# A change to a kernel

A Trainium2 kernel in raw Bass. Each change is traced through the code before it is run; then its result is given, and at the end why.

## The inputs

The reference program's inputs, by name, type and shape:

~~~text
L0_attn_a_x: float32 [4, 1024, 128]
L0_attn_a_Wqkv: float32 [128, 384]
L0_attn_a_bqkv: float32 [384]
L0_attn_a_Wout: float32 [128, 128]
L0_attn_a_bout: float32 [128]
L0_attn_b_Wqkv_w: float32 [384, 128]
L0_attn_b_Wqkv_b: float32 [384]
L0_attn_b_out_w: float32 [128, 128]
L0_attn_b_out_b: float32 [128]
L0_attn_b_distance_decay: float32 [1]
L0_ffn_norm_w: float32 [128]
L0_ffn_w_macro: float32 [4, 128]
L0_ffn_w_micro: float32 [4, 2, 128]
L0_ffn_w1: float32 [8, 256, 128]
L0_ffn_w2: float32 [8, 128, 256]
L1_attn_a_W_qkvb: float32 [3088, 128]
L1_attn_a_W_o: float32 [128, 1024]
L1_attn_a_ln_g: float32 [128]
L1_attn_a_ln_b: float32 [128]
L1_ffn_base_w: float32 [128, 128]
L1_ffn_base_b: float32 [128]
L1_ffn_lora_A: float32 [128, 8]
L1_ffn_lora_B: float32 [8, 8, 128]
L1_ffn_router_w: float32 [8, 128]
L1_ffn_router_b: float32 [8]
~~~

## The kernel

This version passes the check below. Parts that the changes do not touch are left out, as marked.

~~~python
import math
from contextlib import ExitStack
import concourse.bass as bass
from concourse import mybir
ALU = mybir.AluOpType
ACT = mybir.ActivationFunctionType
F32 = mybir.dt.float32
BF16 = mybir.dt.bfloat16
I32 = mybir.dt.int32
AX = mybir.AxisListType.X
P = 128
D = 128
BATCH, SEQ = 4, 1024
TOK = BATCH * SEQ
TILES = TOK // P
TPB = SEQ // P
HEADS, HD = 16, 8
LN_EPS = 1e-5
CHUNK = 512
BANK = 512
# ... lines 21 to 24 left out
    def sb(self, name, shape, dt=F32):
        return self.stack.enter_context(self.nc.sbuf_tensor(name, shape, dt))
    def ps(self, name, shape):
        return self.stack.enter_context(self.nc.psum_tensor(name, shape, F32))
    def sem(self, name):
        return self.nc.alloc_semaphore(name)
def counter(engine, sem, base=0):
    count = [0]
    def link(ins):
        count[0] += 1
        ins.then_inc(sem, 1)
        engine.wait_ge(sem, base + count[0])
    link.count = count
    return link
def over(ap, n):
    return ap.unsqueeze(len(ap.shape)).to_broadcast(list(ap.shape) + [n])
def over_mid(ap, n):
    return ap.unsqueeze(1).to_broadcast([ap.shape[0], n, ap.shape[1]])
def layer_norm(nc, tag, X, XN, XT, ident, gain=None, shift=None, residual=None,
               beside=None):
    beside = beside or {}
    GROUP = 8
    STEPS = TILES // GROUP
    with ExitStack() as stack:
        k = Kit(nc, stack)
        square = k.sb(f"{tag}_square", [P, GROUP, D])
        neg_mean = k.sb(f"{tag}_neg_mean", [P, TILES])
        var = k.sb(f"{tag}_var", [P, TILES])
        std = k.sb(f"{tag}_std", [P, TILES])
        rstd = k.sb(f"{tag}_rstd", [P, TILES])
        eps = k.sb(f"{tag}_eps", [P, 1])
        turned_ps = k.ps(f"{tag}_turned_ps", [P, 2, GROUP, P])
        step_done = k.sem(f"{tag}_step_done")
        mean_ready = k.sem(f"{tag}_mean_ready")
        squared = k.sem(f"{tag}_squared")
        std_ready = k.sem(f"{tag}_std_ready")
        normed = k.sem(f"{tag}_normed")
        turned = k.sem(f"{tag}_turned")
        copied = k.sem(f"{tag}_copied")
        block = stack.enter_context(nc.Block())
        cut = [slice(GROUP * s, GROUP * (s + 1)) for s in range(STEPS)]
# ... lines 66 to 69 left out
            def normalise_step(s):
                dve.wait_ge(std_ready, s + 1)
                link(dve.reciprocal(rstd[:, cut[s]], std[:, cut[s]]))
                for t in range(GROUP * s, GROUP * (s + 1)):
                    scaled = dve.tensor_scalar(XN[:, t, :], X[:, t, :], neg_mean[:, t:t + 1], rstd[:, t:t + 1],
                                               ALU.add, ALU.mult)
                if gain is not None:
                    c = cut[s]
                    link(scaled)
                    link(dve.tensor_tensor(XN[:, c, :], XN[:, c, :], over_mid(gain, GROUP), ALU.mult))
                    scaled = dve.tensor_tensor(XN[:, c, :], XN[:, c, :], over_mid(shift, GROUP), ALU.add)
                scaled.then_inc(normed, 1)
# ... lines 82 to 109 left out
            def _(sp):
                beside["sync"](sp)
        if "gpsimd" in beside or residual is not None:
            @block.gpsimd
            def _(pool):
                if "gpsimd" in beside:
                    beside["gpsimd"](pool)
                if residual is not None:
                    for s, c in enumerate(cut):
                        pool.wait_ge(normed, s + 1)
                        pool.tensor_tensor(residual[:, c, :], residual[:, c, :], XN[:, c, :], ALU.add)
        if XT is not None:
            @block.tensor
            def _(pe):
                for s in range(STEPS):
                    pe.wait_ge(normed, s + 1)
                    if s >= 2:
                        pe.wait_ge(copied, s - 1)
                    for t in range(GROUP):
                        last = pe.transpose(turned_ps[:, s % 2, t, :], XN[:, GROUP * s + t, :], ident)
                    last.then_inc(turned, 1)
# ... lines 131 to 134 left out
VW = 32
# ... lines 136 to 150 left out
        projected = kk.sem(f"{tag}_projected")
        biased = kk.sem(f"{tag}_biased")
        squared = kk.sem(f"{tag}_squared")
# ... lines 154 to 162 left out
        block = stack.enter_context(nc.Block())
# ... lines 164 to 242 left out
        def _(pool):
            for u in range(UNITS):
                b = u % RING
                pool.wait_ge(part2, u + 1)
                pool.tensor_tensor(parts[:, b, 2, :], rest[:, b, :], parts[:, b, 1, :],
                                   ALU.subtract).then_inc(part3, 1)
        @block.sync
        def _(sp):
            for u in range(UNITS):
                c, w = divmod(u, 2)
                sp.wait_ge(part3, u + 1)
                sp.dma_start(parts_dram[w].rearrange("s f t -> f s t")[:, :, c * CHUNK:(c + 1) * CHUNK],
                             parts[:, u % RING, :, :]).then_inc(stored[u % RING], 16)
            for b in range(RING):
                sp.wait_ge(stored[b], 16 * (UNITS // RING))
# ... lines 258 to 280 left out
        top = k.sb(f"{tag}_top", [1, 1])
        row_ps = k.ps(f"{tag}_row_ps", [1, P])
        step_done = k.sem(f"{tag}_step_done")
# ... lines 284 to 286 left out
            def _(dve):
                link = counter(dve, step_done)
                link(dve.tensor_reduce(longest[:, :], longest2[:, :], AX, ALU.max))
                dve.wait_ge(row_done, 1)
                groups = row_ps[:, :].rearrange("o (a w h) -> o w h a", a=2, w=2)
                link(dve.tensor_reduce(of_head[:, :, :], groups, AX, ALU.max))
                link(dve.tensor_tensor(bound[:, :], of_head[:, 0, :], of_head[:, 1, :], ALU.mult))
                link(dve.tensor_reduce(top[:, :], bound[:, :], AX, ALU.max))
                dve.tensor_scalar(wide[:, :], top[:, :], safe ** 2, None, ALU.is_gt)
            @block.tensor
            def _(pe):
                pe.wait_ge(step_done, 1)
                pe.matmul(row_ps[:, :], longest[:, :], ident, start=True, stop=True).then_inc(row_done, 1)
# ... lines 300 to 318 left out
        t_ps = k.ps(f"{tag}_t_ps", [P, 2, 4, P])
# ... lines 320 to 329 left out
        exped = k.sem(f"{tag}_exped")
        turned = k.sem(f"{tag}_turned")
# ... lines 332 to 335 left out
        o_turned = k.sem(f"{tag}_o_turned")
        inverted = k.sem(f"{tag}_inverted")
        normed = k.sem(f"{tag}_normed")
        block = stack.enter_context(nc.Block())
        LOADS = 2 * len(Q_PARTS)
        @block.sync
        def _(sp):
            with sp.Fori(0, HEADS // GH) as hg:
                with sp.Fori(0, BATCH // 2) as bp:
                    for half in range(2):
                        sp.wait_ge(group_done, hg * 4 + bp * 2 + (half + 1))
                        for rows, which, order in ((q_rows, 0, Q_PARTS), (k_rows, 1, K_PARTS)):
                            for n, part in enumerate(order):
                                src = parts_dram[which, part].rearrange("(h e) t -> e h t", e=HD)
                                sp.dma_start(
                                    rows[n * HD:(n + 1) * HD, half, :, :],
                                    src[:, bass.ds(hg * GH, GH), bass.ds(bp * (2 * SEQ) + half * SEQ, SEQ)],
                                ).then_inc(loaded[half], 16)
# ... lines 354 to 394 left out
                        def turn(n):
                            pe.wait_ge(exped, g * UNITS + (n + 1))
                            for side in range(2):
                                if n >= 1:
                                    pe.wait_ge((left_out, right_out)[side], g * UNITS + n)
                                for t in range(4):
                                    kt = 4 * side + t
                                    last = pe.transpose(t_ps[:, side, t, :],
                                                        probs[:, n % RING, kt * P:(kt + 1) * P], ident)
                                last.then_inc(turned, 1)
# ... lines 405 to 441 left out
                dve.sem_inc(tables["free"], 1)
# ... lines 443 to 486 left out
                    dve.sem_inc(tables["free"], 1)
# ... lines 488 to 514 left out
def attend_transposed(nc, tag, V, operands, parts_dram, out_t, shift_dram=None, table=None, slopes=None,
# ... lines 516 to 523 left out
    with ExitStack() as stack:
# ... lines 525 to 532 left out
        exped = k.sem(f"{tag}_exped")
        summed = k.sem(f"{tag}_summed")
        o_out = k.sem(f"{tag}_o_out")
        block = stack.enter_context(nc.Block())
# ... lines 537 to 561 left out
        def _(pool):
            with pool.Fori(0, HEADS // GH) as hg:
                with pool.Fori(0, BATCH // 2) as bp:
                    for half in range(2):
# ... lines 566 to 569 left out
                        if by_pool:
                            for J in range(JT):
# ... lines 572 to 574 left out
                                first, at = probs[:, J % 2, 0, :], SEQ - P - J * P
# ... lines 576 to 707 left out
def normalise(nc, tag, out_t, out_all, ident, residual=None):
    NH = HEADS // GH
    with ExitStack() as stack:
        k = Kit(nc, stack)
        inv = k.sb(f"{tag}_inv", [P, TILES, HEADS])
        t_ps = k.ps(f"{tag}_t_ps", [P, 4, NH, P])
        turned = k.sem(f"{tag}_turned")
        inverted = k.sem(f"{tag}_inverted")
        normed = k.sem(f"{tag}_normed")
        block = stack.enter_context(nc.Block())
        @block.tensor
        def _(pe):
            for t in range(TILES):
                b, qt = divmod(t, TPB)
                if t >= 4:
                    pe.wait_ge(normed, t - 3)
                for hg in range(NH):
                    last = pe.transpose(t_ps[:, t % 4, hg, :], out_t[:, hg * BATCH + b, qt * P:(qt + 1) * P], ident)
                last.then_inc(turned, 1)
        if residual is not None:
            @block.gpsimd
            def _(pool):
                for t in range(TILES):
                    pool.wait_ge(normed, t + 1)
                    pool.tensor_tensor(residual[:, t, :], residual[:, t, :], out_all[:, t, :], ALU.add)
        @block.vector
        def _(dve):
            for t in range(TILES):
                heads = t_ps[:, t % 4, :, :].rearrange("p g (h e) -> p (g h) e", e=VW)
                dve.wait_ge(turned, t + 1)
                dve.reciprocal(inv[:, t, :], heads[:, :, HD]).then_inc(inverted, 1)
                dve.wait_ge(inverted, t + 1)
                dve.tensor_tensor(out_all[:, t, :].rearrange("p (h e) -> p h e", e=HD), heads[:, :, 0:HD],
                                  over(inv[:, t, :], HD), ALU.mult).then_inc(normed, 1)
def project_out(nc, tag, out_all, w_out, b_out, X, ident):
    with ExitStack() as stack:
        k = Kit(nc, stack)
        out_t = k.sb(f"{tag}_out_t", [P, 2, 4, P])
        t_ps = k.ps(f"{tag}_t_ps", [P, 2, 4, P])
        y_ps = k.ps(f"{tag}_y_ps", [P, 2, 4, D])
        turned = k.sem(f"{tag}_turned")
        copied = k.sem(f"{tag}_copied")
        projected = k.sem(f"{tag}_projected")
        biased = k.sem(f"{tag}_biased")
        added = k.sem(f"{tag}_added")
        block = stack.enter_context(nc.Block())
        STEPS = TILES // 4
        @block.tensor
        def _(pe):
            def turn(s):
                if s >= 2:
                    pe.wait_ge(copied, s - 1)
                for t in range(4):
                    last = pe.transpose(t_ps[:, s % 2, t, :], out_all[:, 4 * s + t, :], ident)
                last.then_inc(turned, 1)
# ... lines 763 to 773 left out
        def _(act):
            for s in range(STEPS):
                act.wait_ge(turned, s + 1)
                if s >= 2:
                    act.wait_ge(projected, s - 1)
                act.copy(out_t[:, s % 2, :, :], t_ps[:, s % 2, :, :]).then_inc(copied, 1)
        @block.vector
        def _(dve):
            for s in range(STEPS):
                x = X[:, 4 * s:4 * s + 4, :]
                dve.tensor_tensor(x, x, over_mid(b_out, 4), ALU.add).then_inc(biased, 1)
                dve.wait_ge(projected, s + 1)
                dve.wait_ge(biased, s + 1)
                dve.tensor_tensor(x, x, y_ps[:, s % 2, :, :], ALU.add).then_inc(added, 1)
# ... lines 788 to 800 left out
def attention_layer(nc, tag, X, w, ident, parts_dram, head_of, fetch, attend_all, gpsimd, scalar, safe):
    with ExitStack() as stack:
        k = Kit(nc, stack)
        XN = k.sb(f"{tag}_XN", [P, TILES, D])
# ... lines 805 to 811 left out
        with ExitStack() as inner:
            XT = Kit(nc, inner).sb(f"{tag}_XT", [P, TOK])
            layer_norm(nc, f"{tag}_ln", X, XN, XT, ident,
                       beside={"sync": fetch, "gpsimd": clear_too, "scalar": scalar})
# ... lines 816 to 831 left out
        free = k.sem(f"{tag}_table_free")
# ... lines 833 to 882 left out
def centred_attention(nc, tag, X, ident, parts_dram, shift_dram, head_of):
    with ExitStack() as stack:
        k = Kit(nc, stack)
        XN = k.sb(f"{tag}_XN", [P, TILES, D])
        operands = Operands(tag, k)
        with ExitStack() as inner:
            XT = Kit(nc, inner).sb(f"{tag}_XT", [P, TOK])
# ... lines 890 to 894 left out
def centre_and_split(nc, tag, XT, parts_dram, shift_dram, head_of):
    with ExitStack() as stack:
# ... lines 897 to 904 left out
        shift = k.sb(f"{tag}_shift", [HEADS, TOK], BF16)
        norm_ps = k.ps(f"{tag}_norm_ps", [HEADS, TOK])
        step_done = k.sem(f"{tag}_step_done")
# ... lines 908 to 913 left out
        squared = k.sem(f"{tag}_squared")
# ... lines 915 to 917 left out
        block = stack.enter_context(nc.Block())
        cut = [slice(b * SEQ, (b + 1) * SEQ) for b in range(BATCH)]
# ... lines 920 to 941 left out
        def _(pe):
            for n in range(TOK // BANK):
                pe.wait_ge(squared, n // (SEQ // BANK) + 1)
                pe.matmul(norm_ps[:, n * BANK:(n + 1) * BANK], head_of, squares[:, n * BANK:(n + 1) * BANK],
                          start=True, stop=True).then_inc(norm2_done, 1)
        @block.scalar
        def _(act):
            for b, c in enumerate(cut):
                act.wait_ge(centred, b + 1)
                act.copy(parts[:, 0, c], XT[:, c]).then_inc(part1, 1)
                act.activation(squares[:, c], XT[:, c], ACT.Square).then_inc(squared, 1)
            for b, c in enumerate(cut):
                act.wait_ge(rest1, b + 1)
                act.copy(parts[:, 1, c], rest[:, c]).then_inc(part2, 1)
            for b, c in enumerate(cut):
                act.wait_ge(norm2_done, (b + 1) * (SEQ // BANK))
                act.activation(norm[:, c], norm_ps[:, c], ACT.Sqrt).then_inc(norm_done, 1)
                act.copy(norm2[:, c], norm_ps[:, c]).then_inc(norm_done, 1)
        @block.sync
        def _(sp):
            for b, c in enumerate(cut):
                sp.wait_ge(part3, b + 1)
                sp.dma_start(parts_dram[0].rearrange("s f t -> f s t")[:, :, c], parts[:, :, c]).then_inc(stored, 16)
            for b, c in enumerate(cut):
                sp.wait_ge(shift_done, b + 1)
                sp.dma_start(shift_dram[:, c], shift[:, c]).then_inc(stored, 16)
            sp.wait_ge(stored, 16 * 2 * BATCH)
GROUPS, PER_GROUP = 4, 2
# ... lines 970 to 973 left out
GATES = GROUPS + EXPERTS
# ... lines 975 to 977 left out
CT = CHUNK // P
CHUNKS = TOK // CHUNK
def mixture(nc, tag, X, Z, w, ident, fetch):
    UP_BANKS = 2
    NC = LOOPS * CHUNKS
    with ExitStack() as stack:
# ... lines 984 to 986 left out
        std = k.sb(f"{tag}_std", [P, CT])
        eps = k.sb(f"{tag}_eps", [P, 2])
        square = k.sb(f"{tag}_square", [P, CT, D])
        neg_mean = k.sb(f"{tag}_neg_mean", [P, CT])
        var = k.sb(f"{tag}_var", [P, CT])
# ... lines 992 to 994 left out
        logits = k.sb(f"{tag}_logits", [P, CT, GATES])
        exps = k.sb(f"{tag}_exps", [P, CT, GATES])
        top = k.sb(f"{tag}_top", [P, CT, 1 + GROUPS])
# ... lines 998 to 1009 left out
        turned_ps = k.ps(f"{tag}_turned_ps", [P, CT, P])
# ... lines 1011 to 1015 left out
        std_ready = k.sem(f"{tag}_std_ready")
        normed = k.sem(f"{tag}_normed")
        turned = k.sem(f"{tag}_turned")
# ... lines 1019 to 1021 left out
        shifted = k.sem(f"{tag}_shifted")
        exped = k.sem(f"{tag}_exped")
# ... lines 1024 to 1029 left out
        mean_ready = k.sem(f"{tag}_mean_ready")
        squared = k.sem(f"{tag}_squared")
# ... lines 1032 to 1036 left out
        weights_in = k.sem(f"{tag}_weights_in")
        block = stack.enter_context(nc.Block())
# ... lines 1039 to 1048 left out
        def _(sp):
            fetch(sp)
            sp.sem_inc(weights_in, 1)
        @block.gpsimd
        def _(pool):
            pool.memset(w["before"], 0.0).then_inc(before_set, 1)
            pool.wait_ge(before_set, 1)
            for g in range(1, GROUPS):
                pool.memset(w["before"][:, g, 0:g], 1.0).then_inc(before_set, 1)
            with pool.Fori(0, CHUNKS) as m:
                pool.wait_ge(z_added, m * CT + (LOOPS * TILES + CT))
                x = X[:, bass.ds(m * CT, CT), :]
                pool.tensor_tensor(x, x, Z[:, bass.ds(m * CT + LOOPS * TILES, CT), :], ALU.add)
        @block.tensor
        def _(pe):
            pe.sem_inc(down_done, CT)
            def turn(m):
                pe.wait_ge(normed, m + 1)
                pe.wait_ge(zt_out, m + 1)
                for t in range(CT):
                    last = pe.transpose(turned_ps[:, t, :], scratch[:, t, :], ident)
                last.then_inc(turned, 1)
            def gates(m, half):
# ... lines 1072 to 1102 left out
        def _(act):
# ... lines 1104 to 1114 left out
            def prepare(m, half, more):
# ... lines 1116 to 1120 left out
                act.activation(ZT[:, half, :], turned_ps[:, :, :].rearrange("p t q -> p (t q)"), ACT.Copy,
                               scale=w["norm"]).then_inc(zt_out, 1)
                act.wait_ge(shifted, m + 1)
                act.activation(exps[:, :, :], logits[:, :, :], ACT.Exp).then_inc(exped, 1)
# ... lines 1125 to 1134 left out
            act.wait_ge(weights_in, 1)
# ... lines 1136 to 1138 left out
        def _(dve):
            LINKS = 29
            dve.sem_inc(down_out, 2)
            dve.sem_inc(logits_out, 1)
            dve.sem_inc(z_added, TILES)
            dve.memset(eps[:, 0:1], RMS_EPS).then_inc(chain, 1)
            dve.memset(eps[:, 1:2], LN_EPS).then_inc(chain, 1)
# ... lines 1146 to 1148 left out
            def means_of_x(m):
                x = X[:, bass.ds(m * CT, CT), :]
                dve.tensor_reduce(neg_mean[:, :], x, AX, ALU.add).then_inc(mean_step, 1)
                dve.wait_ge(mean_step, m + 1)
                dve.tensor_scalar(neg_mean[:, :], neg_mean[:, :], -1.0 / D, None, ALU.mult).then_inc(mean_ready, 1)
            def layer_norm_of_x(m):
                dve.wait_ge(ln_std_ready, m + 1)
                dve.reciprocal(ln_std[:, :], ln_std[:, :]).then_inc(inverted, 1)
# ... lines 1157 to 1162 left out
            def mean_square(m, link):
                dve.wait_ge(z_added, m * CT + CT)
                link(dve.tensor_tensor(scratch[:, :, :], chunk_rows(m), chunk_rows(m), ALU.mult))
                dve.tensor_reduce(ms[:, :], scratch[:, :, :], AX, ALU.add).then_inc(ms_ready, 1)
            def normalised(m, link):
                dve.wait_ge(std_ready, m + 1)
                link(dve.reciprocal(std[:, :], std[:, :]))
                dve.tensor_tensor(scratch[:, :, :], chunk_rows(m), over(std[:, :], D), ALU.mult).then_inc(normed, 1)
            def shifted_logits(m, link):
# ... lines 1172 to 1180 left out
                dve.tensor_tensor(fine, fine, over(top[:, :, 1:], PER_GROUP), ALU.subtract).then_inc(shifted, 1)
            def gate_weights(m, half, link):
                dve.wait_ge(exped, m + 1)
# ... lines 1184 to 1213 left out
            def mix(n, half, t):
# ... lines 1215 to 1219 left out
                dve.tensor_reduce(mixed[:, :], weighted[:, :, :].rearrange("p e d -> p d e"), AX,
                                  ALU.add).then_inc(summed, 1)
                dve.wait_ge(summed, tile + 1)
                now, then = (Z[:, bass.ds(at, 1), :].rearrange("p o d -> p (o d)") for at in (tile, tile + TILES))
                dve.tensor_tensor(then, now, mixed[:, :], ALU.add).then_inc(z_added, 1)
# ... lines 1225 to 1258 left out
        w["before"] = k.sb(f"{tag}_before", [P, GROUPS, GROUPS])[:, :, :]
        mixture(nc, f"{tag}_mix", X, Z[:, :, :], w, ident, fetch)
STEPS = BATCH
FH, FD = 16, 64
FW = FH * FD
# ... lines 1264 to 1286 left out
def dots(nc, tag, HT, w, kk, kq, sums, ident):
# ... lines 1288 to 1292 left out
    GROUP_ROWS = 2 * FH
    PRODUCTS = ([("kk", 1, 0), ("kq", 0, 0), ("kq", 1, 0), ("kq", 1, 1)]
# ... lines 1295 to 1298 left out
    def place(kind, t):
        at = [i for i, p in enumerate(PRODUCTS) if p[:2] == (kind, t)]
        return at[0], len(at)
    with ExitStack() as stack:
# ... lines 1303 to 1311 left out
        projected = k.sem(f"{tag}_projected")
# ... lines 1313 to 1319 left out
        turned = k.sem(f"{tag}_turned")
        turned_out = k.sem(f"{tag}_turned_out")
        block = stack.enter_context(nc.Block())
        @block.tensor
        def _(pe):
            pe.sem_inc(reduced, 2 * BURSTS)
            pe.wait_ge(ones_set, 5)
            def project(B, c, u):
                pe.wait_ge(vec_out, (B * FT8 + c) * UNITS + (u + 1))
                at = (FW if u < STEPS else 0) + c * P
                pe.matmul(vec_ps[:, u % SLOTS, :], w["qkv"][:, at:at + P],
                          HT[:, bass.ds(B * CHUNK + (u % STEPS) * SEQ, CHUNK)], start=True,
                          stop=True).then_inc(projected, 1)
# ... lines 1333 to 1347 left out
            with pe.Fori(0, TPB // CT) as B:
# ... lines 1349 to 1359 left out
                for bank in range(BANKS):
# ... lines 1361 to 1364 left out
                    last.then_inc(turned, 1)
        @block.scalar
        def _(act):
            with act.Fori(0, TPB // CT) as B:
                for c in range(FT8):
                    for u in range(UNITS):
                        n = (B * FT8 + c) * UNITS + (u + 1)
                        act.wait_ge(projected, n)
                        act.wait_ge(vec_out, n)
                        act.activation(low[:, u % SLOTS, :], vec_ps[:, u % SLOTS, :], ACT.Relu,
                                       scale=-1.0).then_inc(negated, 1)
                        act.wait_ge(negated, n)
                        act.activation(low[:, u % SLOTS, :], low[:, u % SLOTS, :], ACT.Exp,
                                       scale=-1.0).then_inc(low_done, 1)
                for bank in range(BANKS):
                    act.wait_ge(reduced, (B * FT8 + (FT8 - 1)) * BURSTS + (2 * bank + 2 + 2 * BURSTS))
                    act.copy(summed_sb[:, bank, :], sum_ps[:, bank, :]).then_inc(sums_out, 1)
        def multiply(engine, c, kind, t):
            at, n = place(kind, t)
# ... lines 1384 to 1403 left out
        def _(dve):
            dve.sem_inc(vec_out, SLOTS)
            dve.sem_inc(turned_out, 1)
            def take(B, c, u):
# ... lines 1408 to 1411 left out
                dve.scalar_tensor_tensor(out=vecs[:, c % 2, u, :], in0=vec_ps[:, u % SLOTS, :], scalar=0.0,
                                         in1=low[:, u % SLOTS, :], op0=ALU.max, op1=ALU.add).then_inc(vec_out, 1)
# ... lines 1414 to 1416 left out
            with dve.Fori(0, TPB // CT) as B:
# ... lines 1418 to 1424 left out
                for bank in range(BANKS):
                    dve.wait_ge(turned, B * BANKS + (bank + 1))
                    rows = vec_ps[:, bank, :].rearrange("p (t r) -> p t r", r=P)
                    for a in range(8 * bank, 8 * (bank + 1)):
# ... lines 1429 to 1433 left out
                        at = GROUP_ROWS * (a % 4) + FH * (a // 4 % 2)
                        last = dve.tensor_copy(dst[:, bass.ds(B * CT, CT), :], rows[:, :, at:at + FH])
                    last.then_inc(turned_out, 1)
def combine_values(nc, tag, H, HT, w, kk, kq, sums, ident):
    with ExitStack() as stack:
# ... lines 1439 to 1451 left out
        turned_ps = k.ps(f"{tag}_turned_ps", [P, FW // P, P])
        y_ps = k.ps(f"{tag}_y_ps", [P, 2, BANK])
# ... lines 1454 to 1459 left out
        projected = k.sem(f"{tag}_projected")
# ... lines 1461 to 1465 left out
        turned = k.sem(f"{tag}_turned")
        copied = k.sem(f"{tag}_copied")
        attended = k.sem(f"{tag}_attended")
        added = k.sem(f"{tag}_added")
        block = stack.enter_context(nc.Block())
        @block.tensor
        def _(pe):
            pe.sem_inc(turned, 2)
            pe.sem_inc(attended, 2)
            def project(b, half, s):
                pe.wait_ge(v_out, b * STEPS + (s + 1))
                for c in range(FW // BANK):
                    at = 2 * FW + c * BANK
                    last = pe.matmul(v_ps[:, s % 2, c * BANK:(c + 1) * BANK], ht[:, half, s, :],
                                     w["qkv"][:, at:at + BANK], start=True, stop=True)
                last.then_inc(projected, 1)
            def tile(b, half, final):
                if not final:
                    pe.wait_ge(ht_set, b + 2)
                for t in range(STEPS):
                    n = b * STEPS + (t + 1)
                    pe.wait_ge(mixed_done, n + STEPS)
                    pe.wait_ge(copied, n)
                    for c in range(FW // P):
                        last = pe.transpose(turned_ps[:, c, :], mixed[:, t % 2, c * P:(c + 1) * P], ident)
                    last.then_inc(turned, 1)
                    if not final:
                        project(b + 1, 1 - half, t)
                    pe.wait_ge(copied, n + 1)
                    pe.wait_ge(added, n)
                    for c in range(FW // P):
                        last = pe.matmul(y_ps[:, t % 2, 0:D], mixed_t[:, t % 2, c, :], w["out"][:, c, :],
                                         start=(c == 0), stop=(c == FW // P - 1))
                    last.then_inc(attended, 1)
            for t in range(TILES):
# ... lines 1501 to 1512 left out
        def _(act):
            act.sem_inc(v_out, 2)
            act.sem_inc(copied, 1)
            def take_value(b, half, s):
                act.wait_ge(projected, b * STEPS + (s + 1))
                act.copy(v[:, half, s, :], v_ps[:, s % 2, :]).then_inc(v_out, 1)
            def tile(b, half, final):
                if not final:
                    stage_tokens(act, HT, ht[:, 1 - half, :, :], b + 1).then_inc(ht_set, 1)
                for t in range(STEPS):
                    n = b * STEPS + (t + 1)
                    act.wait_ge(turned, n + 2)
                    act.wait_ge(attended, n)
                    act.copy(mixed_t[:, t % 2, :, :], turned_ps[:, :, :]).then_inc(copied, 1)
# ... lines 1527 to 1531 left out
            act.activation(beta[:, :, :, :].rearrange("p s b h -> p (s b) h"), beta_ps[:, :, :], ACT.Exp,
                           scale=-1.0).then_inc(beta_exp, 1)
# ... lines 1534 to 1541 left out
        def of_tile(b, t, n):
            return over(one(coef[:, t, 0:n, bass.ds(b, 1), :]), FD)
        @block.gpsimd
        def _(pool):
            pool.wait_ge(coef_done, 1)
            with pool.Fori(0, TPB // 2) as i:
                for half in range(2):
                    b = i * 2 + half
                    for t, prod in ((1, prod1), (2, prod2)):
                        pool.wait_ge(v_out, b * STEPS + (t + 3))
                        pool.tensor_tensor(heads(prod[:, half, :, :]), heads(v[:, half, 0:t + 1, :]),
                                           of_tile(b, t, t + 1), ALU.mult).then_inc(scaled, 1)
        @block.vector
        def _(dve):
            dve.sem_inc(mixed_done, STEPS)
            dve.sem_inc(added, 2)
            link = counter(dve, chain)
            link(dve.reciprocal(sums[:, :, :, :, :], sums[:, :, :, :, :]))
            inv_k, inv_q = sums[:, 0, :, :, :], sums[:, 1, :, :, :]
            link(dve.tensor_scalar(inv_q, inv_q, FD ** -0.5, None, ALU.mult))
            for t in range(STEPS):
                for table, inv, n in ((kk, inv_k, t), (kq, inv_q, t + 1)):
                    if n:
                        row = table[:, t, 0:n, :, :]
                        link(dve.tensor_tensor(row, row, inv_k[:, 0:n, :, :], ALU.mult))
                        link(dve.tensor_tensor(row, row, inv[:, t:t + 1, :, :].to_broadcast([P, n, TPB, FH]), ALU.mult))
            dve.wait_ge(beta_exp, 1)
            link(dve.tensor_scalar(beta[:, :, :, :], beta[:, :, :, :], 1.0, None, ALU.add))
            link(dve.reciprocal(beta[:, :, :, :], beta[:, :, :, :]))
            def by(table, t, s):
                return table[:, t, s:s + 1, :, :].to_broadcast([P, s + 1, TPB, FH])
            for t in range(STEPS):
# ... lines 1574 to 1576 left out
                for s in range(t):
                    link(dve.tensor_tensor(term[:, 0:s + 1, :, :], lower[:, s, 0:s + 1, :, :], by(kk, t, s), ALU.mult))
                    link(dve.tensor_tensor(lower[:, t, 0:s + 1, :, :], lower[:, t, 0:s + 1, :, :],
                                           term[:, 0:s + 1, :, :], ALU.subtract))
                if t:
                    link(dve.tensor_tensor(lower[:, t, 0:t, :, :], lower[:, t, 0:t, :, :],
                                           beta[:, t:t + 1, :, :].to_broadcast([P, t, TPB, FH]), ALU.mult))
            for t in range(STEPS):
                for s in range(t, -1, -1):
                    dst = coef[:, t, 0:s + 1, :, :] if s == t else term[:, 0:s + 1, :, :]
                    link(dve.tensor_tensor(dst, lower[:, s, 0:s + 1, :, :], by(kq, t, s), ALU.mult))
                    if s < t:
                        link(dve.tensor_tensor(coef[:, t, 0:s + 1, :, :], coef[:, t, 0:s + 1, :, :],
                                               term[:, 0:s + 1, :, :], ALU.add))
            dve.sem_inc(coef_done, 1)
            def add_output(b, t):
                dve.wait_ge(attended, b * STEPS + (t + 3))
                h = H[:, bass.ds(t * TPB + b, 1), :].rearrange("p o d -> p (o d)")
                dve.tensor_tensor(h, h, y_ps[:, t % 2, 0:D], ALU.add).then_inc(added, 1)
            def tile(b, half, first):
                def room(t):
                    dve.wait_ge(turned, b * STEPS + (t + 1))
                dve.wait_ge(v_out, b * STEPS + 3)
                room(0)
                dve.tensor_tensor(heads(mixed[:, 0:1, :]), heads(v[:, half, 0:1, :]), of_tile(b, 0, 1),
                                  ALU.mult).then_inc(mixed_done, 1)
                if not first:
                    add_output(b - 1, STEPS - 1)
                dve.wait_ge(v_out, b * STEPS + (STEPS + 2))
                dve.tensor_tensor(heads(prod3[:, :, :]), heads(v[:, half, :, :]), of_tile(b, 3, 4),
                                  ALU.mult).then_inc(scaled3, 1)
                dve.wait_ge(scaled, b * 2 + 1)
                room(1)
                dve.tensor_tensor(mixed[:, 1, :], prod1[:, half, 0, :], prod1[:, half, 1, :], ALU.add).then_inc(mixed_done, 1)
                add_output(b, 0)
                dve.wait_ge(scaled3, b + 1)
                dve.tensor_tensor(prod3[:, 0:2, :], prod3[:, 0:2, :], prod3[:, 2:4, :], ALU.add).then_inc(summing, 1)
                dve.wait_ge(scaled, b * 2 + 2)
                dve.tensor_tensor(prod2[:, half, 0, :], prod2[:, half, 0, :], prod2[:, half, 1, :], ALU.add).then_inc(summing, 1)
                dve.wait_ge(summing, b * 2 + 2)
                room(2)
                dve.tensor_tensor(mixed[:, 0, :], prod2[:, half, 0, :], prod2[:, half, 2, :], ALU.add).then_inc(mixed_done, 1)
                add_output(b, 1)
                room(3)
                dve.tensor_tensor(mixed[:, 1, :], prod3[:, 0, :], prod3[:, 1, :], ALU.add).then_inc(mixed_done, 1)
                add_output(b, 2)
            dve.wait_ge(coef_done, 1)
            tile(0, 0, True)
            with dve.Fori(0, TPB // 2 - 1) as i:
                tile(i * 2 + 1, 1, False)
                tile(i * 2 + 2, 0, False)
            tile(TPB - 1, 1, False)
            add_output(TPB - 1, STEPS - 1)
LE, LR = 8, 8
LORA_SCALE = 16 / LR
# ... lines 1632 to 1715 stand in the diff
    "m": {"norm": [P, 1], "gates": [P, GATES], "w1": [P, EXPERTS * F], "w2": [P, FT, D]},
    "f": {"qkv": [P, 3 * FW + FH], "out": [P, FW // P, D], "ln_g": [D], "ln_b": [D]},
    "l": {"lora": [P, D + LE + LR], "lora_b": [LE * LR, D], "router_b": [LE], "base_b": [D]},
}
def weights(tag, k, dram, names):
    loaded = k.sem(f"{tag}_loaded")
    tiles = {n: k.sb(f"{tag}_{n}", shape if len(shape) > 1 else [P] + shape) for n, shape in names.items()}
    tiles = {n: (t[:, :, :] if len(names[n]) == 3 else t[:, :]) for n, t in tiles.items()}
    def fetch(sp):
        for n, shape in names.items():
            src = dram[f"{tag[0]}_{n}"]
            if len(shape) == 1:
                src = src.partition_broadcast(P)
            sp.dma_start(tiles[n], src).then_inc(loaded, 16)
        sp.wait_ge(loaded, 16 * len(names))
    return tiles, fetch
def build(nc, t, out, stages=8, first=0):
    with ExitStack() as stack:
        k = Kit(nc, stack)
        X = k.sb("X", [P, TILES, D])
        ident = k.sb("ident", [P, P])
        parts_dram = nc.dram_tensor("qk_parts", [2, 3, D, TOK], BF16, kind="Internal").ap()
        shift_dram = nc.dram_tensor("shift", [HEADS, TOK], BF16, kind="Internal").ap()
        read = k.sem("x_read")
        ident_set = k.sem("ident_set")
        head_of = k.sb("head_of", [P, VW])
        head_of_set = k.sem("head_of_set")
        x_dram = t["x"].rearrange("b (t p) d -> p (b t) d", p=P)
        with nc.Block() as block:
            @block.sync
            def _(sp):
                sp.dma_start(X[:, :, :], x_dram).then_inc(read, 16)
                sp.wait_ge(read, 16)
            @block.gpsimd
            def _(pool):
                pool.memset(ident[:, :], 0.0).then_inc(ident_set, 1)
                pool.wait_ge(ident_set, 1)
                pool.affine_select(out=ident[:, :], in_=ident[:, :], compare_op=ALU.not_equal, fill=1.0,
                                   base=0, pattern=[[-1, P]], channel_multiplier=1).then_inc(ident_set, 1)
                pool.memset(head_of[:, :], 1.0).then_inc(head_of_set, 1)
                pool.wait_ge(head_of_set, 1)
                pool.affine_select(out=head_of[:, :], in_=head_of[:, :], compare_op=ALU.is_ge, fill=0.0,
                                   base=0, pattern=[[-HD, VW]], channel_multiplier=1).then_inc(head_of_set, 1)
                pool.wait_ge(head_of_set, 2)
                pool.affine_select(out=head_of[:, :], in_=head_of[:, :], compare_op=ALU.is_ge, fill=0.0,
                                   base=HD - 1, pattern=[[HD, VW]], channel_multiplier=-1).then_inc(head_of_set, 1)
# ... lines 1762 to 1766 left out
        todo = [("a", lambda w, fetch: alibi_attention(nc, "a", X, w, idn, parts, head, fetch)),
                ("m0", lambda w, fetch: moe_ffn(nc, "m0", X, w, idn, fetch)),
                ("b", lambda w, fetch: decay_attention(nc, "b", X, w, idn, parts, head, fetch)),
                ("m1", lambda w, fetch: moe_ffn(nc, "m1", X, w, idn, fetch)),
                ("f", lambda w, fetch: fast_weights(nc, "f", X, w, idn, fetch)),
                ("l0", lambda w, fetch: lora_ffn(nc, "l0", X, w, idn, fetch)),
                ("c", lambda: centred_attention(nc, "c", X, idn, parts, shift_dram, head[:, 0:HEADS])),
                ("l1", lambda w, fetch: lora_ffn(nc, "l1", X, w, idn, fetch))]
# ... lines 1775 to 1778 left out
        with nc.Block() as block:
            @block.sync
            def _(sp):
                sp.dma_start(out.rearrange("b (t p) d -> p (b t) d", p=P), X[:, :, :]).then_inc(written, 16)
                sp.wait_ge(written, 16)
def layout(i):
# ... lines 1785 to 1788 left out
    for tag, name, wqkv, bqkv, wout, bout in (
            ("a", "L0_attn_a", "Wqkv", "bqkv", "Wout", "bout"),
            ("b", "L0_attn_b", "Wqkv_w", "Wqkv_b", "out_w", "out_b")):
        turn = (lambda m: m) if tag == "a" else (lambda m: c(m.T))
        b = np.asarray(i[f"{name}_{bqkv}"])
        out |= {f"{tag}_qkv": turn(np.asarray(i[f"{name}_{wqkv}"])), f"{tag}_out": turn(np.asarray(i[f"{name}_{wout}"])),
# ... lines 1795 to 1808 left out
    out["l_lora_b"] = np.asarray(i["L1_ffn_lora_B"]).reshape(LE * LR, D)
# ... lines 1810 to 1823 left out
~~~

## The check

Each version is built for the chip and then run in the instruction-level simulator with its race detector on. The run must end, and the outputs must be finite and agree with the reference within bounds. A version can fail by a data race, a semaphore race, a deadlock, NaN or inf, wrong values, a read of memory that it has not written, or a refusal by the build. The simulator fills memory that was never written with NaN and refuses most reads of bytes that still belong to an earlier tile. The race detector takes semaphore waits and drains, with what follows from them, as order. Queue order serves between TensorE's matmuls and transposes, except in the row-tile case below; on another engine it does not order a compute instruction's write after an earlier compute instruction's read, whatever the distance. It also counts as data races, when nothing orders them, two engines on one PSUM bank and 32-partition quadrant, reads included; two matmuls from different row tiles of one tiling mode into one bank and quadrant; and two Pool instructions in which different Q7 cores both read or both write the same 16 partitions, the cores being counted from each operand's start partition. A wait on an engine's compute instruction covers its earlier compute instructions. Most reads of SBUF or PSUM bytes last written under another tensor's name are refused, padding included.

## Change 1, to the kernel above

~~~diff
--- before.py
+++ after.py
@@ -1632,84 +1632,208 @@
 def lora_ffn(nc, tag, X, w, ident, fetch):
     with ExitStack() as stack:
         k = Kit(nc, stack)
+        LN_TILES = 8
+        LN_STEPS = TILES // LN_TILES
+        FOUR = 4
+        FOURS = TILES // FOUR
+        HALF = TILES // 2
+        PER_HALF = FOURS // 2
+        Y_BUFS = 4
         XN = k.sb(f"{tag}_XN", [P, TILES, D])
         XT = k.sb(f"{tag}_XT", [P, TOK])
-        layer_norm(nc, f"{tag}_ln", X, XN, XT, ident, beside={"sync": fetch})
-        small = k.sb(f"{tag}_small", [P, TILES, LE + LR])
+        square = k.sb(f"{tag}_square", [P, LN_TILES, D])
+        neg_mean = k.sb(f"{tag}_neg_mean", [P, TILES])
+        var = k.sb(f"{tag}_var", [P, TILES])
+        std = k.sb(f"{tag}_std", [P, TILES])
+        eps = k.sb(f"{tag}_eps", [P, 1])
+        logits = k.sb(f"{tag}_logits", [P, TILES, LE])
         top = k.sb(f"{tag}_top", [P, TILES])
         gates = k.sb(f"{tag}_gates", [P, TILES, LE], BF16)
         outer = k.sb(f"{tag}_outer", [P, TILES, LE * LR])
-        outer_t = k.sb(f"{tag}_outer_t", [LE * LR, 2, 4, P])
-        small_ps = k.ps(f"{tag}_small_ps", [P, TILES, LE + LR])
-        t_ps = k.ps(f"{tag}_t_ps", [LE * LR, 2, 4, P])
-        y_ps = k.ps(f"{tag}_y_ps", [P, 2, 4, D])
+        outer_t = k.sb(f"{tag}_outer_t", [LE * LR, 2, FOUR, P])
+        turned_ps = k.ps(f"{tag}_turned_ps", [P, 2, FOUR, P])
+        small_ps = k.ps(f"{tag}_small_ps", [P, 2, HALF, 2 * (LE + LR)])
+        y_ps = k.ps(f"{tag}_y_ps", [P, Y_BUFS, FOUR, D])
+        step_done = k.sem(f"{tag}_step_done")
+        mean_ready = k.sem(f"{tag}_mean_ready")
+        squared = k.sem(f"{tag}_squared")
+        std_ready = k.sem(f"{tag}_std_ready")
+        normed = k.sem(f"{tag}_normed")
+        doubled = k.sem(f"{tag}_doubled")
+        based = k.sem(f"{tag}_based")
+        weights_in = k.sem(f"{tag}_weights_in")
+        x_turned = k.sem(f"{tag}_x_turned")
+        xt_out = k.sem(f"{tag}_xt_out")
         small_done = k.sem(f"{tag}_small_done")
-        step_done = k.sem(f"{tag}_step_done")
         shifted = k.sem(f"{tag}_shifted")
         exped = k.sem(f"{tag}_exped")
         outer_done = k.sem(f"{tag}_outer_done")
-        turned = k.sem(f"{tag}_turned")
-        copied = k.sem(f"{tag}_copied")
+        o_turned = k.sem(f"{tag}_o_turned")
+        ot_out = k.sem(f"{tag}_ot_out")
         projected = k.sem(f"{tag}_projected")
         added = k.sem(f"{tag}_added")
         block = stack.enter_context(nc.Block())
-        LSTEPS = TILES // 4
+        cut = [slice(LN_TILES * s, LN_TILES * (s + 1)) for s in range(LN_STEPS)]
+        halves = [slice(HALF * h, HALF * (h + 1)) for h in range(2)]
+        fours = [slice(FOUR * g, FOUR * (g + 1)) for g in range(FOURS)]
+        @block.sync
+        def _(sp):
+            fetch(sp)
+            sp.sem_inc(weights_in, 1)
+        @block.gpsimd
+        def _(pool):
+            pool.wait_ge(weights_in, 1)
+            assert LORA_SCALE == 2
+            pool.tensor_tensor(w["lora_b"], w["lora_b"], w["lora_b"], ALU.add).then_inc(doubled, 1)
+            for s, c in enumerate(cut):
+                pool.wait_ge(normed, s + 1)
+                pool.tensor_tensor(X[:, c, :], X[:, c, :], over_mid(w["base_b"], LN_TILES), ALU.add).then_inc(based, 1)
         @block.tensor
         def _(pe):
-            for t in range(TILES):
-                last = pe.matmul(small_ps[:, t, :], XT[:, t * P:(t + 1) * P], w["lora"][:, D:D + LE + LR],
-                                 start=True, stop=True)
-            last.then_inc(small_done, 1)
-            def turn(s):
-                if s >= 2:
-                    pe.wait_ge(copied, s - 1)
-                for t in range(4):
-                    last = pe.transpose(t_ps[:, s % 2, t, :], outer[:, 4 * s + t, :], ident)
-                last.then_inc(turned, 1)
-            pe.wait_ge(outer_done, 1)
-            turn(0)
-            for s in range(LSTEPS):
-                if s + 1 < LSTEPS:
-                    turn(s + 1)
-                pe.wait_ge(copied, s + 1)
-                if s >= 2:
-                    pe.wait_ge(added, s - 1)
-                for t in range(4):
-                    tile = 4 * s + t
-                    pe.matmul(y_ps[:, s % 2, t, :], XT[:, tile * P:(tile + 1) * P], w["lora"][:, 0:D],
-                              start=True, stop=False)
-                    last = pe.matmul(y_ps[:, s % 2, t, :], outer_t[:, s % 2, t, :], w["lora_b"],
-                                     start=False, stop=True)
+            def turn_x(g):
+                pe.wait_ge(normed, g // 2 + 1)
+                if g >= 2:
+                    pe.wait_ge(xt_out, g - 1)
+                for t in range(FOUR):
+                    last = pe.transpose(turned_ps[:, g % 2, t, :], XN[:, FOUR * g + t, :], ident)
+                last.then_inc(x_turned, 1)
+            def small(g):
+                pe.wait_ge(xt_out, g + 1)
+                for t in range(FOUR * g, FOUR * (g + 1)):
+                    last = pe.matmul(small_ps[:, t // HALF, t % HALF, 0:LE + LR], XT[:, t * P:(t + 1) * P],
+                                     w["lora"][:, D:D + LE + LR], start=True, stop=True)
+                last.then_inc(small_done, 1)
+            def base(g):
+                if g >= Y_BUFS:
+                    pe.wait_ge(added, g - Y_BUFS + 1)
+                for t in range(FOUR):
+                    at = (FOUR * g + t) * P
+                    pe.matmul(y_ps[:, g % Y_BUFS, t, :], XT[:, at:at + P], w["lora"][:, 0:D], start=(t == 0),
+                              stop=False)
+            def turn_outer(g):
+                pe.wait_ge(outer_done, g // PER_HALF + 1)
+                if g >= 2:
+                    pe.wait_ge(ot_out, g - 1)
+                else:
+                    pe.wait_ge(xt_out, FOURS - 1 + g)
+                for t in range(FOUR):
+                    last = pe.transpose(turned_ps[0:LE * LR, g % 2, t, :], outer[:, FOUR * g + t, :], ident)
+                last.then_inc(o_turned, 1)
+            def lora(g):
+                pe.wait_ge(ot_out, g + 1)
+                for t in range(FOUR):
+                    last = pe.matmul(y_ps[:, g % Y_BUFS, t, :], outer_t[:, g % 2, t, :], w["lora_b"],
+                                     start=False, stop=(t == FOUR - 1))
                 last.then_inc(projected, 1)
+            for g in range(FOURS):
+                turn_x(g)
+                if g == 1:
+                    pe.wait_ge(weights_in, 1)
+                if g >= 1:
+                    small(g - 1)
+                if 2 <= g < 2 + Y_BUFS:
+                    base(g - 2)
+            small(FOURS - 1)
+            pe.wait_ge(doubled, 1)
+            turn_outer(0)
+            for g in range(FOURS):
+                if g + 1 < FOURS:
+                    turn_outer(g + 1)
+                lora(g)
+                if g >= 1 and g + 3 < FOURS:
+                    base(g + 3)
         @block.scalar
         def _(act):
-            act.wait_ge(shifted, 1)
-            act.activation(small[:, :, 0:LE], small[:, :, 0:LE], ACT.Exp).then_inc(exped, 1)
-            for s in range(LSTEPS):
-                act.wait_ge(turned, s + 1)
-                if s >= 2:
-                    act.wait_ge(projected, s - 1)
-                act.copy(outer_t[:, s % 2, :, :], t_ps[:, s % 2, :, :]).then_inc(copied, 1)
+            def spread(s):
+                act.wait_ge(mean_ready, s + 1)
+                for t in range(LN_TILES):
+                    n = LN_TILES * s + t
+                    last = act.activation(square[:, t, :], X[:, n, :], ACT.Square, bias=neg_mean[:, n:n + 1],
+                                          accum_out=var[:, n:n + 1])
+                last.then_inc(squared, 1)
+                act.wait_ge(squared, s + 1)
+                act.activation(std[:, cut[s]], var[:, cut[s]], ACT.Sqrt, bias=eps[:, 0:1],
+                               scale=1.0 / D).then_inc(std_ready, 1)
+            def keep_x(g):
+                act.wait_ge(x_turned, g + 1)
+                act.copy(XT[:, FOUR * P * g:FOUR * P * (g + 1)],
+                         turned_ps[:, g % 2, :, :].rearrange("p t q -> p (t q)")).then_inc(xt_out, 1)
+            def exponentials(h):
+                act.wait_ge(shifted, h + 1)
+                act.activation(logits[:, halves[h], :], logits[:, halves[h], :], ACT.Exp).then_inc(exped, 1)
+            def keep_outer(g):
+                act.wait_ge(o_turned, g + 1)
+                if g >= 2:
+                    act.wait_ge(projected, g - 1)
+                act.copy(outer_t[:, g % 2, :, :], turned_ps[0:LE * LR, g % 2, :, :]).then_inc(ot_out, 1)
+            spread(0)
+            spread(1)
+            keep_x(0)
+            keep_x(1)
+            spread(2)
+            keep_x(2)
+            keep_x(3)
+            spread(3)
+            keep_x(4)
+            keep_x(5)
+            exponentials(0)
+            keep_x(6)
+            keep_x(7)
+            keep_outer(0)
+            exponentials(1)
+            for g in range(1, FOURS):
+                keep_outer(g)
         @block.vector
         def _(dve):
             link = counter(dve, step_done)
-            dve.wait_ge(small_done, 1)
-            logits, mid = small[:, :, 0:LE], small[:, :, LE:]
-            link(dve.tensor_tensor(logits, small_ps[:, :, 0:LE], over_mid(w["router_b"], TILES), ALU.add))
-            link(dve.tensor_scalar(mid, small_ps[:, :, LE:], LORA_SCALE, None, ALU.mult))
-            link(dve.tensor_reduce(top[:, :], logits, AX, ALU.max))
-            dve.tensor_tensor(logits, logits, over(top[:, :], LE), ALU.subtract).then_inc(shifted, 1)
-            dve.wait_ge(exped, 1)
-            link(dve.tensor_reduce(top[:, :], logits, AX, ALU.add))
-            link(dve.reciprocal(top[:, :], top[:, :]))
-            link(dve.tensor_tensor(gates[:, :, :], logits, over(top[:, :], LE), ALU.mult))
-            dve.tensor_tensor(outer[:, :, :].rearrange("p t (e r) -> p t e r", r=LR), over(gates[:, :, :], LR),
-                              mid.unsqueeze(2).to_broadcast([P, TILES, LE, LR]), ALU.mult).then_inc(outer_done, 1)
-            for s in range(LSTEPS):
-                x = X[:, 4 * s:4 * s + 4, :]
-                link(dve.tensor_tensor(x, x, over_mid(w["base_b"], 4), ALU.add))
-                dve.wait_ge(projected, s + 1)
-                dve.tensor_tensor(x, x, y_ps[:, s % 2, :, :], ALU.add).then_inc(added, 1)
+            link(dve.memset(eps[:], LN_EPS))
+            def mean(s):
+                c = cut[s]
+                link(dve.tensor_reduce(neg_mean[:, c], X[:, c, :], AX, ALU.add))
+                dve.tensor_scalar(neg_mean[:, c], neg_mean[:, c], -1.0 / D, None, ALU.mult).then_inc(mean_ready, 1)
+            def normalise_step(s):
+                dve.wait_ge(std_ready, s + 1)
+                link(dve.reciprocal(std[:, cut[s]], std[:, cut[s]]))
+                for t in range(LN_TILES * s, LN_TILES * (s + 1)):
+                    last = dve.tensor_scalar(XN[:, t, :], X[:, t, :], neg_mean[:, t:t + 1], std[:, t:t + 1],
+                                             ALU.add, ALU.mult)
+                last.then_inc(normed, 1)
+            def shift(h):
+                c = halves[h]
+                dve.wait_ge(small_done, PER_HALF * (h + 1))
+                dve.wait_ge(weights_in, 1)
+                link(dve.tensor_tensor(logits[:, c, :], small_ps[:, h, :, 0:LE], over_mid(w["router_b"], HALF), ALU.add))
+                link(dve.tensor_reduce(top[:, c], logits[:, c, :], AX, ALU.max))
+                dve.tensor_tensor(logits[:, c, :], logits[:, c, :], over(top[:, c], LE), ALU.subtract).then_inc(shifted, 1)
+            def weigh(h):
+                c = halves[h]
+                dve.wait_ge(exped, h + 1)
+                link(dve.tensor_reduce(top[:, c], logits[:, c, :], AX, ALU.add))
+                link(dve.reciprocal(top[:, c], top[:, c]))
+                link(dve.tensor_tensor(gates[:, c, :], logits[:, c, :], over(top[:, c], LE), ALU.mult))
+                mid = small_ps[:, h, :, LE:LE + LR].unsqueeze(2).to_broadcast([P, HALF, LE, LR])
+                dve.tensor_tensor(outer[:, c, :].rearrange("p t (e r) -> p t e r", r=LR), over(gates[:, c, :], LR),
+                                  mid, ALU.mult).then_inc(outer_done, 1)
+            def add(g):
+                c = fours[g]
+                dve.wait_ge(projected, g + 1)
+                dve.wait_ge(based, g // 2 + 1)
+                dve.tensor_tensor(X[:, c, :], X[:, c, :], y_ps[:, g % Y_BUFS, :, :], ALU.add).then_inc(added, 1)
+            mean(0)
+            mean(1)
+            mean(2)
+            normalise_step(0)
+            mean(3)
+            normalise_step(1)
+            normalise_step(2)
+            shift(0)
+            normalise_step(3)
+            weigh(0)
+            shift(1)
+            add(0)
+            weigh(1)
+            for g in range(1, FOURS):
+                add(g)
 WEIGHTS = {
     "a": {"qkv": [P, 3 * D], "out": [P, D], "b_qk": [P, 2], "b_v": [D], "b_out": [D]},
     "b": {"qkv": [P, 3 * D], "out": [P, D], "b_qk": [P, 2], "b_v": [D], "b_out": [D], "decay": [1]},
~~~

### Trace

1. Hunks, in order.
- Constants: LN_TILES=8, LN_STEPS=4, FOUR=4, FOURS=8, HALF=16, PER_HALF=4, Y_BUFS=4.
- The `layer_norm` call goes; its `square`, `neg_mean`, `var`, `std`, `eps` become local, without `rstd`.
- `small` becomes `logits`. PSUM becomes `turned_ps`, `small_ps` and `y_ps`, and semaphores are added.
- `sync` fetches weights. `gpsimd` doubles `lora_b` and adds `base_b` to X.
- `tensor` gets `turn_x`, `small`, `base`, `turn_outer`, `lora`; `scalar` gets `spread`, `keep_x`, `exponentials`, `keep_outer`; `vector` gets `mean` to `add`.

2. PSUM space. `turned_ps` is 2·4·128·4 = 4096 B, or 2 banks. `small_ps` is 2·16·32·4 = 4096 B, 2 banks with one half each. `y_ps` is 4·4·128·4 = 8192 B, 4 banks. That makes 8 of 8. Does an outer tensor hold a bank? `norm_ps` of `[HEADS, TOK]` already takes all 16 KiB within the same `build`, so none does. SBUF gains about 4 KiB of `square` beside roughly 64 KiB of large tensors, far below the limit.

3. Removed waits. The block end after `layer_norm` ordered the weights, XT and X for everyone. The replacements are `weights_in`, `xt_out`, `normed` and `based`. PE waits `weights_in` at g==1, before `small(0)`, its first use of `w["lora"]`. Pool waits it first. DVE waits it in `shift`, before `router_b`. `fetch` ends on `sp.wait_ge(loaded, 64)`, so the increment follows all four DMAs in full.

4. Statistics. `link(dve.memset(eps[:], LN_EPS))` completes before `mean(0)`, so ACT's `mean_ready` wait covers `eps`. `mean` links the reduce before scaling in place. `spread(s)` writes eight slots of `square` and eight columns of `var`. Does `spread(1)` overwrite `square` unordered? ACT waits `squared >= s+1` on the last activation before going on, which covers all eight writes. The Sqrt reads `var` behind that wait. DVE reciprocates `std` in place after `std_ready` and links before using it. `neg_mean` reaches `normalise_step` ordered through `mean_ready`, ACT and `std_ready`.

5. Pool's write to X. It waits `normed >= s+1`. Readers of cut s are `mean(s)`, `spread(s)` and `normalise_step(s)`. The wait covers the DVE reads, and ACT's reads precede `std_ready`, which DVE awaited. `add(g)` waits `based >= g//2+1`: g=0,1 need 1, g=7 needs 4, and eight tiles are two fours. All Pool operands start at partition 0, so cores keep their own partitions. The operands are SBUF only, which Pool may access.

6. Doubling `lora_b`. LORA_SCALE = 16/8 = 2.0, so the assert holds. The printed `weights` makes tiles per tag and `fetch` reloads them from DRAM, so only the SBUF copy is doubled. Scaling moves from `mid` to B by a power of two, leaving the product equal. PE waits `doubled` before any `lora`.

7. `turned_ps` reuse. `turn_x(2)` waits `xt_out` 1, meaning `keep_x(0)`; `turn_x(7)` waits 6, meaning `keep_x(5)`, the last reader of bank 1. `turn_outer(0)` waits 7: `keep_x(6)` was the last reader of bank 0. `turn_outer(1)` waits 8, for `keep_x(7)`. `turn_outer(2)` waits `ot_out` 1 and `turn_outer(7)` waits 6. ACT and PE never meet on a bank. The outer transpose writes 64 partitions, and ACT reads `0:LE * LR`, the same 64.

8. `small_ps`. Tiles 0 to 15 go to bank 0 by `small(0..3)`, 16 to 31 to bank 1. `shift(0)` waits 4 and `shift(1)` waits 8. Does PE write bank 0 while DVE reads it? `small(4)` has t//16=1, and bank 0 is never written again. Columns 16 to 31 are unwritten, but reads take only 0:8 and 8:16. Each start clears bits, not data, so earlier columns survive. `shift` and `weigh` each take one PSUM tensor, within DVE's limit.

9. `y_ps` accumulation. Base uses `start=(t == 0)` with four matmuls in one bank. Would t=1..3 add stale sums? The Trainium skill's page on PSUM says a first-flagged matmul clears the bits of the whole bank over the quadrants written; all 128 partitions are written, so t=1..3 find clear bits and overwrite. `lora(g)` then adds, with no other start in that bank between. Reuse: `base(4)` waits `added` 1 and `base(7)` waits 4, each after DVE read that bank. The stop flag falls only on t=3; the same page says that flag has no observable effect.

10. Row tiles. Base contracts 128 rows and LoRA 64, into one bank. All LoRA operands start at partition 0, just as the removed pair did; they are not two row positions of one tiling mode. PSUM writes land in issue order.

11. SBUF reuse. `keep_outer(2)` waits `projected` 1, so `lora(0)` has left slot 0; `keep_outer(7)` waits 6. `lora(g)` waits `ot_out` g+1. `weigh(0)` overwrites `top`, which `shift(0)`'s unlinked subtract read: `exped` comes after ACT's wait on `shifted`, carried by that subtract. `logits` passes DVE to ACT to DVE on the same pair.

12. Deadlock, early part. DVE runs means 0–2, then `normalise_step(0)` needs `spread(0)`. ACT runs `spread(0)`, `spread(1)`, then `keep_x(0)` and `keep_x(1)`, which need only `normed` 1. `spread(2)` needs `mean_ready` 3, already given. `keep_x(2)`, `keep_x(3)` need `normed` 2. `spread(3)` needs `mean(3)`, issued after `normalise_step(0)`. PE's `turn_x(4)` needs `normed` 3, then `small(3)` gives `small_done` 4 from `xt_out` 4. So `shift(0)` proceeds before `normalise_step(3)` without a cycle. `exponentials(0)` follows `keep_x(5)`, which needs only `normed` 3 and `xt_out` 4.

13. Deadlock, late part. `turn_x(6)`, `turn_x(7)` need `normed` 4, which follows `shift(0)`. `small(7)` gives 8, so `shift(1)` runs. `keep_outer(0)` needs `turn_outer(0)`, needing `outer_done` 1 from `weigh(0)`, whose exponentials precede it on ACT. `add(0)` stands before `weigh(1)`: does `lora(0)` need `weigh(1)`? It needs `turn_outer(0)`, `turn_outer(1)`, both with `outer_done` 1, and `ot_out` 1, so no. `lora(1)` needs `keep_outer(1)` after `exponentials(1)`, which `shift(1)` released. `base(4)` needs `add(0)`. `turn_outer(4)`, at loop g=3, needs `outer_done` 2; before it, `base(5)` at g=2 needs `added` 2, hence `weigh(1)` then `add(1)`, with `lora(1)` already done. At g=4 `base(7)` needs `added` 4, and `lora(3)` was issued at g=3. The chain ends.

14. Semaphores. The lists count 18 per call against 9 plus 7, so four more over two calls; the total cannot be formed from the printed lines. Every new one has a single incrementing engine and only rises.

15. Weighing: no fault emerged. The riskiest new access is the shared-bank accumulation in `y_ps`, closed by `start=(t == 0)` together with `pe.wait_ge(added, g - Y_BUFS + 1)`. Left-over risk is the unseen semaphore total and the builder's handling of those flags. The forecast is a pass.

Verdict before the run: it passes the check (chance of passing: 88 in 100).

### Result

The version passed the check. It also gave the right result on a Trainium2 chip.

## Why change 1 passed

A near version was refused by the build:

~~~text
AssertionError: scalar_tensor_tensor: in1 lowers to [[1024, 128], [32, 16], [0, 8], [1, 8]], which has 3 free dimensions of more than one element; the compiler back end takes at most two besides the partition dimension (contiguous dimensions merge: slice or rearrange the operand so that they do, or issue one scalar_tensor_tensor per outer index) (the compiler back end: "ScalarTensorTensor instruction requires 2D or 3D inputs")
  line 1893, in <lambda>: ("l0", lambda w, fetch: lora_ffn(nc, "l0", X, w, idn, fetch)),
  line 1782, in lora_ffn: @block.vector
  line 1828, in _: weigh(0)
  line 1811, in weigh: dve.scalar_tensor_tensor(out=outer[:, c, :].rearrange("p t (e r) -> p t e r", r=LR),
~~~

From that version to this one:

~~~diff
--- before.py
+++ after.py
@@ -1660,4 +1660,5 @@
         std_ready = k.sem(f"{tag}_std_ready")
         normed = k.sem(f"{tag}_normed")
+        doubled = k.sem(f"{tag}_doubled")
         based = k.sem(f"{tag}_based")
         weights_in = k.sem(f"{tag}_weights_in")
@@ -1683,4 +1684,6 @@
         def _(pool):
             pool.wait_ge(weights_in, 1)
+            assert LORA_SCALE == 2
+            pool.tensor_tensor(w["lora_b"], w["lora_b"], w["lora_b"], ALU.add).then_inc(doubled, 1)
             for s, c in enumerate(cut):
                 pool.wait_ge(normed, s + 1)
@@ -1732,4 +1735,5 @@
                     base(g - 2)
             small(FOURS - 1)
+            pe.wait_ge(doubled, 1)
             turn_outer(0)
             for g in range(FOURS):
@@ -1809,7 +1813,6 @@
                 link(dve.tensor_tensor(gates[:, c, :], logits[:, c, :], over(top[:, c], LE), ALU.mult))
                 mid = small_ps[:, h, :, LE:LE + LR].unsqueeze(2).to_broadcast([P, HALF, LE, LR])
-                dve.scalar_tensor_tensor(out=outer[:, c, :].rearrange("p t (e r) -> p t e r", r=LR),
-                                         in0=over(gates[:, c, :], LR), scalar=LORA_SCALE, in1=mid,
-                                         op0=ALU.mult, op1=ALU.mult).then_inc(outer_done, 1)
+                dve.tensor_tensor(outer[:, c, :].rearrange("p t (e r) -> p t e r", r=LR), over(gates[:, c, :], LR),
+                                  mid, ALU.mult).then_inc(outer_done, 1)
             def add(g):
                 c = fours[g]
~~~

The place where the build refused the near version is the outer product in `weigh`. Its operand `mid` is `small_ps[:, h, :, LE:LE + LR].unsqueeze(2).to_broadcast([P, HALF, LE, LR])`, which lowers to free dimensions `[32, 16], [0, 8], [1, 8]`. Three of them hold more than one element and none merge.

The near version passed this operand as `in1` of `scalar_tensor_tensor`. The message states the rule: that instruction takes at most two free dimensions besides the partition dimension. The rule comes from the message.

The passing version uses `dve.tensor_tensor(..., mid, ALU.mult)`, which built with the same operand. The removed code also gave `tensor_tensor` a three-free-dimension broadcast.

`tensor_tensor` has no place for the scalar, so the factor LORA_SCALE = 16/8 = 2 moves to `pool.tensor_tensor(w["lora_b"], w["lora_b"], w["lora_b"], ALU.add)`. The assert ties that sum to the factor 2. `pe.wait_ge(doubled, 1)` stands before every `lora` matmul, and Pool itself waits `weights_in`, so the doubling follows the load and precedes the use. A version without that wait was not run.

The trace in hindsight. The forecast was right. Step 6 (doubling, assert, `doubled` wait) and steps 7 to 13 (slot reuse and progress) carry it. Step 8 tested `weigh` only for the columns it reads and for "one PSUM tensor, within DVE's limit"; the three free dimensions of `mid`, where the near version broke, were never examined, so that risk was passed over rather than closed. Step 14 left the semaphore total open, resting on lines left out; the build settles it. The simulator run and the chip's right result settle, for this kernel, the doubt that step 15 left about the builder's handling of the start flags on step 9's four shared-bank groups.

To carry over. When a change gives a broadcast operand to `scalar_tensor_tensor`, count its free dimensions after merging: more than two of over one element is refused, even where `tensor_tensor` takes the same operand.
